# A change to a kernel

A Trainium2 kernel in Tile for eight cores. Each change is traced through the code before it is run; then its result is given, and at the end why.

## The inputs

From the reference program:

~~~python
kernel_name = 'mk_prb_d1_jaxref_r4_a5c8c1'
~~~

The reference program's inputs, by name, type and shape, before any split over the cores:

~~~text
L0_attn_x: bfloat16 [8, 1024, 256]
L0_attn_Wq: bfloat16 [256, 1024]
L0_attn_bq: bfloat16 [1024]
L0_attn_Wkv: bfloat16 [256, 256]
L0_attn_bkv: bfloat16 [256]
L0_attn_Wo: bfloat16 [1024, 256]
L0_ffn_W_r: bfloat16 [256, 256]
L0_ffn_W_k: bfloat16 [256, 256]
L0_ffn_W_v: bfloat16 [256, 256]
L0_ffn_mu_r: bfloat16 [256]
L0_ffn_mu_k: bfloat16 [256]
~~~

## The kernel

This version passes the check below. Lines that stand in the diff are not repeated here, as marked.

~~~python
import math
import numpy as np
import concourse.bass as bass
import concourse.tile as tile
from concourse import mybir
from concourse.kernels.custom_comms.operand import get_peer_info
from concourse.kernels.custom_comms.mesh import tile_mesh_allgather_device
from concourse.libnrt import ArmIdentity
BF16 = mybir.dt.bfloat16
I32 = mybir.dt.int32
F32 = mybir.dt.float32
ACTF = mybir.ActivationFunctionType
ALU = mybir.AluOpType
PE, ACT, DVE, POOL, SP = (
    mybir.EngineType.PE,
    mybir.EngineType.Activation,
    mybir.EngineType.DVE,
    mybir.EngineType.Pool,
    mybir.EngineType.SP,
)
T, E, H, D = 1024, 256, 8, 128
NT = T // 128
SCALE = 1.0 / math.sqrt(D)
# ... lines 24 to 31 stand in the diff
    pos = np.arange(T, dtype=np.float32)[:, None]
    inv = np.exp(-math.log(10000.0) * np.arange(0, D, 2, dtype=np.float32) / D).astype(np.float32)
    ang = pos * inv[None, :]
    pe = np.zeros((T, D), np.float32)
# ... lines 36 to 41 stand in the diff
def kernel(tc: tile.TileContext, ins: dict, outs: list) -> None:
    import ml_dtypes
    nc = tc.nc
    out = outs[0]
    x = ins["L0_attn_x"][0]
    cores = _core_table()
    pe_np = _pe_table().astype(ml_dtypes.bfloat16)
    pe_dram = nc.inline_tensor(pe_np, name="pe_table")
    from contextlib import ExitStack
    with ExitStack() as es:
        cst = es.enter_context(tc.sbuf_pool(name="cst", bufs=1))
        wrk = es.enter_context(tc.sbuf_pool(name="wrk", bufs=2))
        pts = es.enter_context(tc.sbuf_pool(name="pts", bufs=8))
        ps_s = es.enter_context(tc.psum_pool(name="ps_s", bufs=2))
        ps_o = es.enter_context(tc.psum_pool(name="ps_o", bufs=2))
        ps_m = es.enter_context(tc.psum_pool(name="ps_m", bufs=2))
        x_sb = cst.tile([128, NT, E], BF16, name="x_sb")
        xr_ = x.rearrange("(t p) e -> p t e", p=128)
        wkv = cst.tile([128, 2, 256], BF16, name="wkv")
        wq = cst.tile([128, 2, H * D], BF16, name="wq")
        pe = cst.tile([128, T], BF16, name="pe")
        rows = cst.tile([16, 128], BF16, name="rows")
        bv = cst.tile([128, D], BF16, name="bv")
        wffn = cst.tile([128, 3, 2, 256], BF16, name="wffn")
        wo = cst.tile([128, H, E], BF16, name="wo")
        eps_t = cst.tile([128, 1], F32, name="eps_t")
        nc.vector.memset(eps_t[:], EPS)
        scr = cst.tile([128, 2], F32, name="scr")
        nc.sync.dma_start(out=x_sb[:, 0:2, :], in_=xr_[:, 0:2, :])
        nc.sync.dma_start(out=x_sb[:, 2:4, :], in_=xr_[:, 2:4, :])
        nc.sync.dma_start(out=wkv[:], in_=ins["L0_attn_Wkv"].rearrange("(c p) n -> p c n", p=128))
        nc.sync.dma_start(out=wq[:], in_=ins["L0_attn_Wq"].rearrange("(c p) n -> p c n", p=128))
        nc.sync.dma_start(out=pe[:], in_=pe_dram[:, :])
        nc.sync.dma_start(out=x_sb[:, 4:8, :], in_=xr_[:, 4:8, :])
        for i, nme in enumerate(("L0_ffn_W_r", "L0_ffn_W_k", "L0_ffn_W_v")):
            nc.sync.dma_start(out=wffn[:, i], in_=ins[nme].rearrange("(c p) n -> p c n", p=128))
        nc.sync.dma_start(out=wo[:], in_=ins["L0_attn_Wo"].rearrange("(h d) e -> d h e", d=D))
        nc.scalar.activation(scr[:, 0:1], eps_t[:], ACTF.Sqrt)
        nc.scalar.dma_start(out=rows[0:8, :], in_=ins["L0_attn_bq"].rearrange("(h d) -> h d", d=D))
        nc.scalar.dma_start(out=rows[8:10, :], in_=ins["L0_attn_bkv"].rearrange("(c d) -> c d", d=D))
        nc.scalar.dma_start(out=rows[10:12, :], in_=ins["L0_ffn_mu_r"].rearrange("(c d) -> c d", d=128))
        nc.scalar.dma_start(out=rows[12:14, :], in_=ins["L0_ffn_mu_k"].rearrange("(c d) -> c d", d=128))
        sp_rank = nc.sync.partition_id()
        ones = cst.tile([128, 128], BF16, name="ones")
        nc.vector.memset(ones[:], 1.0)
        mhalf = cst.tile([128, 4], F32, name="mhalf")
        nc.gpsimd.memset(mhalf[:], -0.5)
        warm = cst.tile([128, 512], BF16, name="warm")
        nc.vector.memset(warm[:], 0.0)
        ident = cst.tile([128, 128], BF16, name="ident")
        nc.gpsimd.affine_select(
            out=ident[:], in_=ones[:], pattern=[[-1, 128]], compare_op=ALU.is_equal,
            fill=0.0, base=0, channel_multiplier=1,
        )
        nc.gpsimd.dma_start(out=bv[:], in_=ins["L0_attn_bkv"][D : 2 * D].partition_broadcast(128))
        xT = cst.tile([128, 2, T + 2], BF16, name="xT")
        nc.vector.memset(xT[:, :, 0:1], 0.0)
        vaug = cst.tile([128, NT, D + 1], BF16, name="vaug")
        nc.vector.memset(vaug[:, :, D : D + 1], 1.0)
        recv = []
        for i, (q0, n) in enumerate(SENDS):
            r = cst.tile([128, 8, n * E], BF16, name=f"recv{i}")
            recv.append(r)
        recs = cst.tile([128, NT * H], F32, name="recs")
        flag = cst.tile([128, 1], I32, name="flag")
        flags = cst.tile([128, 8, 1], I32, name="flags")
        mine = [cst.tile([128, n * E], BF16, name=f"mine{i}") for i, (q0, n) in enumerate(SENDS)]
        mv = cst.tile([128, NT, 2], F32, name="mv")
        rstd = cst.tile([128, NT], F32, name="rstd")
        kT = cst.tile([128, T], BF16, name="kT")
        qT = cst.tile([128, H, T], BF16, name="qT")
        y = cst.tile([128, NT, E], F32, name="y")
        wT = cst.tile([128, 3, 2, 256], BF16, name="wT")
        cols = cst.tile([128, 16], F32, name="cols")
        def warm_up(n):
            pw = ps_m.tile([128, 512], F32, name="m")
            for _ in range(n):
                nc.tensor.matmul(pw[:], warm[:, 0:128], warm[:], start=True, stop=True)
        def ln_stats(t0, n):
            for t in range(t0, t0 + n):
                st = wrk.tile([128, 6], F32, name="st", bufs=8)
                nc.vector.bn_stats(out=st[:], in_=x_sb[:, t, :])
                sts[t] = st
            for t in range(t0, t0 + n):
                nc.vector.bn_aggr(out=mv[:, t, :], in_=sts[t][:])
            if t0 < 4:
                nc.scalar.activation(rstd[:, t0 : t0 + n], mv[:, t0 : t0 + n, 1], ACTF.Sqrt, bias=eps_t[:])
            else:
                ve = wrk.tile([128, 4], F32, name="ve")
                nc.gpsimd.tensor_scalar(ve[:, 0:n], mv[:, t0 : t0 + n, 1], EPS, None, ALU.add)
                nc.gpsimd.tensor_tensor(rstd[:, t0 : t0 + n], ve[:, 0:n], mhalf[:, 0:n], ALU.pow)
        sts = {}
        def ln_norm(t0):
            if t0 < 4:
                nc.vector.reciprocal(rstd[:, t0 : t0 + 2], rstd[:, t0 : t0 + 2])
            res = []
            for t in (t0, t0 + 1):
                xn = wrk.tile([128, E], BF16, name="xn", bufs=8)
                nc.vector.tensor_scalar(
                    xn[:], x_sb[:, t, :], mv[:, t, 0:1], rstd[:, t : t + 1], ALU.subtract, ALU.mult
# ... lines 142 to 147 stand in the diff
                for c in range(2):
# ... lines 149 to 154 stand in the diff
                nc.vector.tensor_copy(xT[:, :, 1 + t0 * 128 : 1 + (t0 + 2) * 128], pt[:])
            else:
                nc.scalar.copy(out=xT[:, :, 1 + t0 * 128 : 1 + (t0 + 2) * 128], in_=pt[:])
        def bias_cols():
# ... lines 159 to 174 stand in the diff
                    nc.tensor.matmul(
                        pv[:, i, :], xT[:, c, 1 + t * 128 : 1 + (t + 1) * 128], wkv[:, c, D : 2 * D],
                        start=c == 0, stop=c == 1,
                    )
# ... lines 179 to 189 stand in the diff
                    start=c == 0, stop=c == 1 and not (on_act and hf == 0),
                )
# ... lines 192 to 202 stand in the diff
                for c in range(2):
# ... lines 204 to 213 stand in the diff
            d = wrk.tile([128, 2, 512], BF16, name="dx")
# ... lines 215 to 226 stand in the diff
            for c in range(2):
                nc.tensor.matmul(
                    pk[:], wT[:, 1, c, dc * 128 : (dc + 1) * 128], xk[:, c, :], start=c == 0, stop=c == 1
                )
# ... lines 231 to 236 stand in the diff
            for i in range(2):
                tt = tp * 2 + i
                for c in range(2):
                    nc.tensor.matmul(
                        pr[:, i, :], xr[:, c, tt * 128 : (tt + 1) * 128], wT[:, 0, c, :], start=c == 0, stop=c == 1
                    )
# ... lines 243 to 248 stand in the diff
            for i in range(2):
                tt = tp * 2 + i
                for c in range(2):
                    nc.tensor.matmul(
                        pv[:, i, :], ka[:, c, tt * 128 : (tt + 1) * 128], wT[:, 2, c, :], start=c == 0, stop=c == 1
# ... lines 254 to 259 stand in the diff
        def flag_rows():
            cl = wrk.tile([128, NT * H], F32, name="cl", bufs=1)
            nc.vector.tensor_scalar(cl[:], recs[:], REC_LO, REC_HI, ALU.max, ALU.min)
            ne = wrk.tile([128, NT * H], BF16, name="ne", bufs=1)
            nc.vector.tensor_tensor(ne[:], recs[:], cl[:], ALU.not_equal)
            return ne
        def flag_send(ne):
            pc = ps_s.tile([128, NT * H], F32, name="s")
            nc.tensor.matmul(pc[:], ones[:], ne[:], start=True, stop=True)
            with nc.allow_low_precision("row counts are small integers"):
                nc.vector.tensor_reduce(out=flag[:], in_=pc[:], axis=mybir.AxisListType.X, op=ALU.max)
            cc.remote_dma_broadcast_einops(
                flags[:], flag[:], remote_sem=cc.sems[len(SENDS)], repeat="R p f -> S p R f"
            )
        def safe_path():
            mask = cst.tile([128, 1920], F32, name="sf_mask")
            nc.gpsimd.memset(mask[:], 0.0)
            nc.gpsimd.affine_select(
                out=mask[:], in_=mask[:], pattern=[[-1, 1920]], compare_op=ALU.is_ge,
                fill=-1e30, base=896, channel_multiplier=1,
            )
            mine_all = cst.tile([128, NT * E], BF16, name="sf_mine")
            every = cst.tile([128, 8, NT * E], BF16, name="sf_every")
            with tc.For_i(0, NT, 1) as qi:
                with tc.For_i(0, H, 1) as hi:
                    sc = cst.tile([128, T], F32, name="sf_sc")
                    for c in range(2):
                        ps = ps_m.tile([128, 512], F32, name="m")
                        nc.tensor.matmul(
                            ps[:], qT[:, bass.ds(hi, 1), bass.ds(qi * 128, 128)].rearrange("p a b -> p (a b)"),
                            kT[:, c * 512 : (c + 1) * 512], start=True, stop=True,
                        )
                        nc.vector.tensor_tensor(
                            sc[:, c * 512 : (c + 1) * 512], ps[:],
                            mask[:, bass.ds(896 + c * 512 - qi * 128, 512)], ALU.add,
                        )
                    mx = cst.tile([128, 1], F32, name="sf_mx")
                    nc.vector.tensor_reduce(out=mx[:], in_=sc[:], axis=mybir.AxisListType.X, op=ALU.max)
                    nc.vector.tensor_scalar(mx[:], mx[:], -SCALE, None, ALU.mult)
                    pr = cst.tile([128, T], BF16, name="sf_p")
                    den = cst.tile([128, 1], F32, name="sf_den")
                    nc.scalar.activation(pr[:], sc[:], ACTF.Exp, bias=mx[:], scale=SCALE, accum_out=den[:])
                    nc.vector.reciprocal(den[:], den[:])
                    tp = ps_m.tile([128, NT, 128], BF16, name="m")
                    for j in range(NT):
                        nc.tensor.transpose(tp[:, j, :], pr[:, j * 128 : (j + 1) * 128], ident[:])
                    pT = cst.tile([128, NT, 128], BF16, name="sf_pT")
                    nc.vector.tensor_copy(pT[:], tp[:])
                    o = ps_m.tile([128, D], F32, name="m")
                    for j in range(NT):
                        nc.tensor.matmul(o[:], pT[:, j, :], vaug[:, j, 0:D], start=j == 0, stop=j == NT - 1)
                    on = cst.tile([128, D], BF16, name="sf_on")
                    nc.vector.tensor_scalar(on[:], o[:], den[:], None, ALU.mult)
                    to = ps_m.tile([128, 128], BF16, name="m")
                    nc.tensor.transpose(to[:], on[:], ident[:])
                    oT = cst.tile([128, 128], BF16, name="sf_oT")
                    nc.vector.tensor_copy(oT[:], to[:])
                    po = ps_m.tile([128, E], F32, name="m")
                    nc.tensor.matmul(
                        po[:], oT[:], wo[:, bass.ds(hi, 1), :].rearrange("p a b -> p (a b)"), start=True, stop=True
                    )
                    yq = y[:, bass.ds(qi, 1), :].rearrange("p a b -> p (a b)")
                    nc.vector.tensor_tensor(yq, yq, po[:], ALU.add)
            nc.vector.tensor_copy(mine_all[:], y[:].rearrange("p a b -> p (a b)"))
            tile_mesh_allgather_device(
                tc, every[:], mine_all[:], "R p f -> S p R f", replica_groups=[list(range(8))]
            )
            for t in range(NT):
                nc.sync.dma_start(
                    out=out.rearrange("b (t p) e -> p b t e", p=128)[:, :, t, :],
                    in_=every[:, :, t * E : (t + 1) * E],
                )
        with tc.collective(
            replica_groups=[list(range(8))], shared_outs=[r[:] for r in recv] + [flags[:]], sems=len(SENDS) + 1
        ) as cc:
            def send(i):
                if i < len(SENDS):
                    q0, n = SENDS[i]
                for arm in tc.SwitchCoreId([POOL]):
                    rank = arm.logical % 8
                    base = arm.logical % 128 - rank
                    me = cores[(arm.pa.node_id, arm.logical % 128)]
                    if rank == 0:
                        total = 0
                        for r in range(1, 8):
                            src = cores[(arm.pa.node_id, base + r)]
                            total += bin(get_peer_info(src, me).peer_dma_mask).count("1")
                        if i == 0:
                            cc.wait_entry_barrier(synchronizes=[])
                        else:
                            cc.wait_inc(cc.sems[i - 1], total, acquire=[recv[i - 1][:]])
                    elif i < len(SENDS):
                        tgt = cores[(arm.pa.node_id, base)]
                        info = get_peer_info(me, tgt)
                        cc.remote_dma(
                            recv[i][:, rank, :], mine[i][:], remote_sem=cc.sems[i],
                            pid=info.peer_pid, routing_id=info.peer_routing_id,
                            dma_engine_mask=info.peer_dma_mask,
                        )
                ov = out.rearrange("b (t p) e -> p b t e", p=128)
                with tc.If(sp_rank == 0, preferred_fallthrough_block=True):
                    if i < len(SENDS):
                        nc.sync.dma_start(
                            out=ov[:, 0, q0 : q0 + n, :], in_=mine[i][:].rearrange("p (t e) -> p t e", t=n)
                        )
                    if i > 0:
                        q0, n = SENDS[i - 1]
                        for t in range(n):
# ... lines 368 to 423 stand in the diff
            S_units, PV_units = [], []
            for qt in ORDER:
                nj = qt + 1
                js = [list(range(j, min(j + 2, nj))) for j in range(0, nj, 2)]
                for g in range(len(HGROUPS)):
# ... lines 429 to 444 stand in the diff
                for jj, j in enumerate(js):
                    nc.tensor.matmul(
                        s[:, jj, 0:n], kT[:, j * 128 : (j + 1) * 128],
                        qT[:, h0 : h0 + nh, qt * 128 : (qt + 1) * 128], start=True, stop=True,
                    )
                nc.scalar.activation(p[:, 0:jn, 0:n], s[:, 0:jn, 0:n], ACTF.Exp, scale=SCALE)
                if js[-1] == qt:
                    dg = p[:, jn - 1, 0:n]
                    nc.gpsimd.affine_select(
                        out=dg, in_=dg, pattern=[[0, nh], [1, 128]], compare_op=ALU.is_ge,
# ... lines 455 to 467 stand in the diff
                    for hh in range(nh):
                        nc.tensor.matmul(
# ... lines 470 to 506 stand in the diff
                if ("fv", qt // 4, qt % 4 // 2) in done:
                    finish(nc.vector, qt, po[:], y[:, qt, :])
                else:
                    nc.vector.tensor_tensor(y[:, qt, :], po[:], x_sb[:, qt, :], ALU.add)
                    projected.add(qt)
            projected = set()
            def gated(qt, t):
                if qt in projected:
                    finish(nc.gpsimd, qt, t, y[:, qt, :])
                else:
                    nc.gpsimd.tensor_tensor(y[:, qt, :], t, x_sb[:, qt, :], ALU.add)
            def finish(eng, qt, a, b):
                for i, (q0, n) in enumerate(SENDS):
                    if q0 <= qt < q0 + n:
                        k = qt - q0
                        eng.tensor_tensor(mine[i][:, k * E : (k + 1) * E], a, b, ALU.add)
                        sent[i] = sent.get(i, 0) + 1
# ... lines 524 to 539 stand in the diff
                run(("st", 2))
                run(("n", 0))
                run(("n", 2))
                nc.scalar.activation(scr[:, 1:2], eps_t[:], ACTF.Exp)
# ... lines 544 to 581 stand in the diff
                transpose_o(last, len(HGROUPS) - 1)
                flag_send(ne)
                fin(last, HGROUPS[-1][0])
            send(len(SENDS))
            cc.wait_inc(cc.sems[len(SENDS)], 16, acquire=[flags[:]])
        any_bad = cst.tile([128, 1], I32, name="any_bad")
        with nc.allow_low_precision("integer maximum of row counts"):
            nc.vector.tensor_reduce(out=any_bad[:], in_=flags[:, :, 0], axis=mybir.AxisListType.X, op=ALU.max)
        bad = nc.values_load(any_bad[0:1, 0:1])
        with tc.If(bad > 0, preferred_fallthrough_block=False):
            safe_path()
~~~

## The check

Each version is built for the chip and then run in the instruction-level simulator with its race detector on. The run must end, and the outputs must be finite and agree with the reference within bounds. A version can fail by a data race, a semaphore race, a deadlock, NaN or inf, wrong values, a read of memory that it has not written, or a refusal by the build. The simulator fills memory that was never written with NaN and refuses most reads of bytes that still belong to an earlier tile. Tile gives a tile its slot at its first write; tiles of one tag take their slots in the order in which the code first writes them, while other ready work may be reordered; a deadlock over slots is found when the kernel is built.

## Change 1, to the kernel above

~~~diff
--- before.py
+++ after.py
@@ -24,8 +24,8 @@
 EPS = 1e-5
 HGROUPS = [(0, 3), (3, 3), (6, 2)]
 REC_LO, REC_HI = 1e-25, 1e25
-ORDER = [3, 2, 4, 1, 5, 0, 6, 7]
-SENDS = [(2, 2), (4, 2), (0, 2), (6, 1), (7, 1)]
+ORDER = [1, 0, 2, 3, 4, 5, 6, 7]
+SENDS = [(0, 2), (2, 2), (4, 2), (6, 1), (7, 1)]
 def input_shard_spec():
     return {"L0_attn_x": (("core_a", "core_b", "hbm"), None, None)}
 def _pe_table():
@@ -36,6 +36,25 @@
     pe[:, 0::2] = np.sin(ang)
     pe[:, 1::2] = np.cos(ang)
     return np.ascontiguousarray(pe.T)
+class _Model:
+    HOP = 180
+    def __init__(self):
+        self.t = {"pe": 5600, "act": 5700, "dve": 5600, "pool": 3000}
+        self.ready = {}
+        self.rings = {"m": [5600, 5600], "o": [5600, 5600], "s": [5600, 5600], "on": [0] * 6, "ot": [0]}
+        self.open = {}
+    def op(self, eng, ns, *needs):
+        start = max([self.t[eng]] + [self.at(n) for n in needs])
+        self.t[eng] = start + ns
+        return start + ns + self.HOP
+    def at(self, need):
+        return need if isinstance(need, (int, float)) else self.ready.get(need, 1e12)
+    def slot(self, ring):
+        return self.rings[ring][0]
+    def take(self, ring):
+        self.rings[ring].pop(0)
+    def free(self, ring, when):
+        self.rings[ring].append(when)
 def _core_table():
     arms = [ArmIdentity(k, n=512) for k in range(512)]
     return {(a.pa.node_id, a.logical % 128): a.pa for a in arms}
@@ -142,6 +161,12 @@
                 )
                 res.append(xn)
             return res
+        def ln_model(t0, what):
+            if what == "st":
+                r = M.op("dve", 820)
+                M.ready["st", t0] = M.op("pool", 900, r)
+            else:
+                M.ready["n", t0] = M.op("dve", 520, ("st", t0))
         def ln_transpose(t0, xns):
             pt = ps_m.tile([128, 2, 256], BF16, name="m")
             for i, xn in enumerate(xns):
@@ -149,6 +174,11 @@
                     nc.tensor.transpose(
                         pt[:, c, i * 128 : (i + 1) * 128], xn[:, c * 128 : (c + 1) * 128], ident[:]
                     )
+            if t0 >= 4:
+                e = M.op("pe", 290, ("n", t0), M.slot("m"))
+                M.take("m")
+                M.ready["x", t0] = M.op("act", 480, e)
+                M.free("m", M.ready["x", t0])
             return pt
         def ln_copy(t0, pt):
             if t0 < 4:
@@ -159,16 +189,24 @@
             pt = ps_o.tile([128, 16], BF16, name="o")
             nc.tensor.transpose(pt[:, 0:14], rows[0:14, :], ident[0:14, 0:14])
             nc.scalar.copy(out=cols[:, 0:14], in_=pt[:, 0:14])
+        M = _Model()
+        started = []
         def k_half(hf):
             cs = slice(hf * 512, (hf + 1) * 512)
-            pk = (ps_m if hf else ps_s).tile([128, 512], F32, name="m" if hf else "s")
+            ring = "m" if hf else "s"
+            pk = (ps_m if hf else ps_s).tile([128, 512], F32, name=ring)
             for c in range(2):
                 nc.tensor.matmul(
                     pk[:], wkv[:, c, 0:D], xT[:, c, 1 + hf * 512 : 1 + (hf + 1) * 512], start=c == 0, stop=c == 1
                 )
             nc.vector.scalar_tensor_tensor(kT[:, cs], pk[:], cols[:, 8:9], pe[:, cs], ALU.add, ALU.add)
+            e = M.op("pe", 530, ("x", 4 * hf), ("x", 4 * hf + 2), M.slot(ring))
+            M.take(ring)
+            M.ready["k", hf] = M.op("dve", 660, e)
+            M.free(ring, M.ready["k", hf])
         def v_half(hf):
-            pv = (ps_m if hf else ps_s).tile([128, 4, D], F32, name="m" if hf else "s")
+            ring = "m" if hf else "s"
+            pv = (ps_m if hf else ps_s).tile([128, 4, D], F32, name=ring)
             for i in range(4):
                 t = hf * 4 + i
                 for c in range(2):
@@ -179,11 +217,19 @@
             nc.vector.tensor_tensor(
                 vaug[:, hf * 4 : hf * 4 + 4, 0:D], pv[:], bv[:].unsqueeze(1).to_broadcast([128, 4, D]), ALU.add
             )
+            e = M.op("pe", 550, ("x", 4 * hf), ("x", 4 * hf + 2), M.slot(ring))
+            M.take(ring)
+            M.ready["v", hf] = M.op("dve", 600, e)
+            M.free(ring, M.ready["v", hf])
         def q_half(hf, h):
             cs = slice(hf * 512, (hf + 1) * 512)
-            early = hf == 0 and h % 4 >= 2
-            pq = (ps_o if early else ps_m).tile([128, 512], F32, name="o" if early else "m")
-            on_act = h in ((1, 4, 6) if hf == 0 else (1, 3, 5, 7))
+            ring = "o" if not started and M.slot("o") < M.slot("m") else "m"
+            pq = (ps_o if ring == "o" else ps_m).tile([128, 512], F32, name=ring)
+            e = max(M.t["pe"], M.slot(ring), M.at(("x", 4 * hf)), M.at(("x", 4 * hf + 2))) + 530 + M.HOP
+            late = max(M.t["dve"], e) + 660
+            on_act = max(M.t["act"], e) + 570 + (260 if hf == 0 else 0) < late - 100
+            M.t["pe"] = e - M.HOP + (260 if on_act and hf == 0 else 0)
+            M.take(ring)
             for c in range(2):
                 nc.tensor.matmul(
                     pq[:], wq[:, c, h * D : (h + 1) * D], xT[:, c, 1 + hf * 512 : 1 + (hf + 1) * 512],
@@ -192,11 +238,16 @@
             if on_act and hf == 0:
                 nc.tensor.matmul(pq[:], ident[:], pe[:, cs], start=False, stop=True)
                 nc.scalar.activation(qT[:, h, cs], pq[:], ACTF.Identity, bias=cols[:, h : h + 1])
+                M.ready["q", hf, h] = r = M.op("act", 570, e + 260)
             elif on_act:
                 nc.scalar.activation(qT[:, h, cs], pq[:], ACTF.Identity, bias=cols[:, h : h + 1])
                 nc.gpsimd.tensor_tensor(qT[:, h, cs], qT[:, h, cs], pe[:, cs], ALU.add)
+                r = M.op("act", 570, e)
+                M.ready["q", hf, h] = M.op("pool", 1100, r)
             else:
                 nc.vector.scalar_tensor_tensor(qT[:, h, cs], pq[:], cols[:, h : h + 1], pe[:, cs], ALU.add, ALU.add)
+                M.ready["q", hf, h] = r = M.op("dve", 660, e)
+            M.free(ring, r)
         def w_transpose(i):
             pt = ps_m.tile([128, 2, 256], BF16, name="m")
             for do in range(2):
@@ -204,10 +255,11 @@
                     nc.tensor.transpose(
                         pt[:, c, do * 128 : (do + 1) * 128], wffn[:, i, do, c * 128 : (c + 1) * 128], ident[:]
                     )
-            if i == 2:
-                nc.scalar.mul(out=wT[:, i], in_=pt[:], mul=0.5)
-            else:
-                nc.scalar.copy(out=wT[:, i], in_=pt[:])
+            nc.scalar.mul(out=wT[:, i], in_=pt[:], mul=0.5 if i == 2 else 1.0)
+            e = M.op("pe", 290, M.slot("m"))
+            M.take("m")
+            M.ready["w", i] = M.op("act", 480, e)
+            M.free("m", M.ready["w", i])
         mixes, kacts, tanhs = {}, {}, {}
         def mix_d(hf):
             a = hf * 512
@@ -215,12 +267,14 @@
             nc.gpsimd.tensor_tensor(d[:], xT[:, :, 1 + a : 513 + a], xT[:, :, a : 512 + a], ALU.subtract)
             mixes[hf] = [d] + [wrk.tile([128, 2, 512], BF16, name=f"mix{i}") for i in range(2)]
             kacts[hf] = wrk.tile([128, 2, 512], BF16, name="ka")
+            M.ready["md", hf] = M.op("pool", 2070, ("x", 4 * hf), ("x", 4 * hf + 2))
         def mix(hf, i, c):
             a = hf * 512
             nc.vector.scalar_tensor_tensor(
                 mixes[hf][1 + i][:, c, :], mixes[hf][0][:, c, :], cols[:, 10 + 2 * i + c : 11 + 2 * i + c],
                 xT[:, c, a : 512 + a], ALU.mult, ALU.add,
             )
+            M.ready["mix", hf, i, c] = M.op("dve", 660, ("md", hf))
         def ffn_k(hf, dc):
             xk, ka = mixes[hf][2], kacts[hf]
             pk = ps_m.tile([128, 512], F32, name="m")
@@ -231,6 +285,11 @@
             rk = wrk.tile([128, 512], BF16, name="rk")
             nc.scalar.activation(rk[:], pk[:], ACTF.Relu)
             nc.gpsimd.tensor_tensor(ka[:, dc, :], rk[:], rk[:], ALU.mult)
+            e = M.op("pe", 530, ("w", 1), ("mix", hf, 1, 0), ("mix", hf, 1, 1), M.slot("m"))
+            M.take("m")
+            r = M.op("act", 480, e)
+            M.free("m", r)
+            M.ready["ka", hf, dc] = M.op("pool", 1100, r)
         def ffn_r(hf, tp):
             xr = mixes[hf][1]
             pr = ps_m.tile([128, 2, E], F32, name="m")
@@ -243,6 +302,10 @@
             th = wrk.tile([128, 2, E], BF16, name="th", bufs=4)
             nc.scalar.activation(th[:], pr[:], ACTF.Tanh, scale=0.5)
             tanhs[hf, tp] = th
+            e = M.op("pe", 530, ("w", 0), ("mix", hf, 0, 0), ("mix", hf, 0, 1), M.slot("m"))
+            M.take("m")
+            M.ready["th", hf, tp] = M.op("act", 480, e)
+            M.free("m", M.ready["th", hf, tp])
         def ffn_v(hf, tp):
             ka, th = kacts[hf], tanhs[hf, tp]
             pv = ps_m.tile([128, 2, E], F32, name="m")
@@ -254,6 +317,11 @@
                     )
             t = wrk.tile([128, 2, E], F32, name="gated")
             nc.vector.scalar_tensor_tensor(t[:], th[:], 1.0, pv[:], ALU.add, ALU.mult)
+            e = M.op("pe", 530, ("w", 2), ("ka", hf, 0), ("ka", hf, 1), M.slot("m"))
+            M.take("m")
+            r = M.op("dve", 600, e, ("th", hf, tp))
+            M.free("m", r)
+            M.op("pool", 1300, r)
             for i in range(2):
                 gated(hf * 4 + tp * 2 + i, t[:, i, :])
         zero_reg = nc.gpsimd.to_reg(0.0)
@@ -368,56 +436,63 @@
                             nc.sync.dma_start(
                                 out=ov[:, 1:8, q0 + t, :], in_=recv[i - 1][:, 1:8, t * E : (t + 1) * E]
                             )
-            fill = []
             done = set()
             def run(key):
                 if key in done:
-                    return 0
+                    return
                 done.add(key)
-                for dep in tasks[key][2]:
+                for dep in tasks[key][1]:
                     run(dep)
                 tasks[key][0]()
-                return tasks[key][1]
+                if key[0] in ("st", "n") and key[1] >= 4:
+                    ln_model(key[1], key[0])
             tasks = {}
-            def task(key, cost, fn, deps=()):
-                tasks[key] = (fn, cost, list(deps))
+            def task(key, fn, deps=(), needs=(), side=None):
+                tasks[key] = (fn, list(deps), list(needs), side)
             xns = {}
             for hf in range(2):
                 x01, x23 = hf * 4, hf * 4 + 2
+                xs = [("x", x01), ("x", x23)]
                 for t0 in (x01, x23):
-                    task(("st", t0), 0, lambda t0=t0: ln_stats(t0, 2))
-                    task(("n", t0), 0, lambda t0=t0: xns.__setitem__(t0, ln_norm(t0)), [("st", t0)])
-                    task(("x", t0), 512, lambda t0=t0: ln_copy(t0, ln_transpose(t0, xns[t0])), [("n", t0)])
-                task(("k", hf), 1024, lambda hf=hf: k_half(hf), [("x", x01), ("x", x23)])
-                task(("v", hf), 1024, lambda hf=hf: v_half(hf), [("x", x01), ("x", x23)])
+                    task(("st", t0), lambda t0=t0: ln_stats(t0, 2), side="dve")
+                    task(
+                        ("n", t0), lambda t0=t0: xns.__setitem__(t0, ln_norm(t0)), [("st", t0)], [("st", t0)], side="dve"
+                    )
+                    task(("x", t0), lambda t0=t0: ln_copy(t0, ln_transpose(t0, xns[t0])), [("n", t0)], [("n", t0)])
+                task(("k", hf), lambda hf=hf: k_half(hf), xs, xs)
+                task(("v", hf), lambda hf=hf: v_half(hf), xs, xs)
                 for h in range(H):
-                    task(("q", hf, h), 1024, lambda hf=hf, h=h: q_half(hf, h), [("x", x01), ("x", x23)])
-                task(("md", hf), 0, lambda hf=hf: mix_d(hf), [("x", x01), ("x", x23)])
+                    task(("q", hf, h), lambda hf=hf, h=h: q_half(hf, h), xs, xs)
+                task(("md", hf), lambda hf=hf: mix_d(hf), xs, xs, side="pool")
                 for i in range(2):
                     for c in range(2):
-                        task(("mix", hf, i, c), 0, lambda hf=hf, i=i, c=c: mix(hf, i, c), [("md", hf)])
+                        task(
+                            ("mix", hf, i, c), lambda hf=hf, i=i, c=c: mix(hf, i, c), [("md", hf)], [("md", hf)], side="dve"
+                        )
                 for dc in range(2):
-                    task(("fk", hf, dc), 1024, lambda hf=hf, dc=dc: ffn_k(hf, dc), [("w", 1), ("mix", hf, 1, 0), ("mix", hf, 1, 1)])
+                    d = [("w", 1), ("mix", hf, 1, 0), ("mix", hf, 1, 1)]
+                    task(("fk", hf, dc), lambda hf=hf, dc=dc: ffn_k(hf, dc), d, d)
                 for tp in range(2):
-                    task(("fr", hf, tp), 1024, lambda hf=hf, tp=tp: ffn_r(hf, tp), [("w", 0), ("mix", hf, 0, 0), ("mix", hf, 0, 1)])
+                    d = [("w", 0), ("mix", hf, 0, 0), ("mix", hf, 0, 1)]
+                    task(("fr", hf, tp), lambda hf=hf, tp=tp: ffn_r(hf, tp), d, d)
                     task(
-                        ("fv", hf, tp), 1024, lambda hf=hf, tp=tp: ffn_v(hf, tp),
+                        ("fv", hf, tp), lambda hf=hf, tp=tp: ffn_v(hf, tp),
                         [("w", 2), ("fk", hf, 0), ("fk", hf, 1), ("fr", hf, tp)],
+                        [("w", 2), ("ka", hf, 0), ("ka", hf, 1), ("th", hf, tp)],
                     )
             for i in range(3):
-                task(("w", i), 512, lambda i=i: w_transpose(i))
-            task("cols", 16, bias_cols)
-            ffn = lambda hf: [("fk", hf, 0), ("fk", hf, 1), ("fr", hf, 0), ("fr", hf, 1), ("fv", hf, 0), ("fv", hf, 1)]
+                task(("w", i), lambda i=i: w_transpose(i))
+            task("cols", bias_cols)
             plan = {
-                3: [("q", 0, 6), ("st", 6), ("q", 0, 7), ("w", 2), ("n", 4), ("n", 6), ("x", 4), ("x", 6)],
-                2: [("k", 1), ("v", 1)] + [("q", 1, h) for h in range(H)] + [("md", 1)],
+                1: [("st", 4), ("st", 6)],
+                0: [("w", 1), ("w", 0), ("w", 2), ("n", 4), ("n", 6), ("x", 4), ("x", 6)],
+                2: [("md", 1), ("k", 1), ("v", 1), ("q", 1, 0), ("q", 1, 1), ("q", 1, 2), ("q", 1, 3)],
+                3: [("q", 1, 4), ("q", 1, 5), ("q", 1, 6), ("q", 1, 7), ("mix", 0, 1, 0), ("mix", 0, 1, 1)],
                 4: [
-                    ("mix", 0, 1, 0), ("mix", 0, 1, 1), ("fk", 0, 0), ("mix", 0, 0, 0), ("fk", 0, 1), ("mix", 0, 0, 1),
-                    ("fr", 0, 0), ("fv", 0, 0), ("fr", 0, 1), ("fv", 0, 1),
+                    ("fk", 0, 0), ("mix", 0, 0, 0), ("fk", 0, 1), ("mix", 0, 0, 1), ("fr", 0, 0), ("fv", 0, 0),
+                    ("fr", 0, 1), ("fv", 0, 1), ("mix", 1, 1, 0), ("mix", 1, 1, 1),
                 ],
-                1: [("mix", 1, 1, 0), ("mix", 1, 1, 1)],
                 5: [("fk", 1, 0), ("mix", 1, 0, 0), ("fk", 1, 1), ("mix", 1, 0, 1), ("fr", 1, 0), ("fr", 1, 1)],
-                0: [],
                 6: [("fv", 1, 0), ("fv", 1, 1)],
                 7: [],
             }
@@ -429,16 +504,16 @@
                     us = [(qt, g, tuple(j)) for j in js]
                     S_units += [us[-1]] + us[:-1]
                     PV_units += us
-            ptile, otile, ots, onts, pos = {}, {}, {}, {}, [0]
+            ptile, otile, ots, onts = {}, {}, {}, {}
             post = []
             def emit_s(u):
                 qt, g, js = u
                 h0, nh = HGROUPS[g]
                 hf = qt // 4
                 for h in range(h0, h0 + nh):
-                    pos[0] += run(("q", hf, h))
+                    run(("q", hf, h))
                 for j in js:
-                    pos[0] += run(("k", j // 4))
+                    run(("k", j // 4))
                 s = ps_s.tile([128, 2, 512], F32, name="s")
                 p = pts.tile([128, 2, 3 * 128], BF16, name="p")
                 n, jn = nh * 128, len(js)
@@ -455,13 +530,26 @@
                         fill=zero_reg, base=0, channel_multiplier=-1,
                     )
                 ptile[u] = p
-                pos[0] += jn * n
+                e = M.op("pe", jn * n * 0.513 + 10, M.slot("s"), *s_needs(u))
+                M.take("s")
+                r = M.op("act", 70 + jn * n * 0.833, e)
+                M.free("s", r)
+                M.ready["p", u] = M.op("pool", 150 + n * 0.83, r) if js[-1] == qt else r
+            def s_needs(u):
+                qt, g, js = u
+                h0, nh = HGROUPS[g]
+                return [("q", qt // 4, h) for h in range(h0, h0 + nh)] + [("k", j // 4) for j in js]
+            def pv_needs(u):
+                return [("p", u)] + [("v", j // 4) for j in u[2]] + ([M.slot("o")] if u[2][0] == 0 else [])
             def emit_pv(u):
                 qt, g, js = u
                 h0, nh = HGROUPS[g]
+                started.append(u)
                 for j in js:
-                    pos[0] += run(("v", j // 4))
+                    run(("v", j // 4))
+                e = M.op("pe", len(js) * nh * 67, *pv_needs(u))
                 if js[0] == 0:
+                    M.take("o")
                     otile[qt, g] = ps_o.tile([128, 3, D + 1], F32, name="o")
                 o, p = otile[qt, g], ptile.pop(u)
                 for jj, j in enumerate(js):
@@ -470,37 +558,46 @@
                             o[:, hh, :], p[:, jj, hh * 128 : (hh + 1) * 128], vaug[:, j, :],
                             start=j == 0 and hh == 0, stop=j == qt, skip_group_check=True,
                         )
-                pos[0] += len(js) * nh * 129
                 if js[-1] == qt:
                     rec = recs[:, qt * H + h0 : qt * H + h0 + nh]
                     nc.vector.reciprocal(rec, o[:, 0:nh, D])
-                    on = wrk.tile([128, 3, D], BF16, name="on", bufs=3)
+                    on = wrk.tile([128, 3, D], BF16, name="on", bufs=6)
                     nc.vector.tensor_tensor(
                         on[:, 0:nh, :], o[:, 0:nh, 0:D], rec.unsqueeze(2).to_broadcast([128, nh, D]), ALU.mult
                     )
                     onts[qt, g] = on
+                    r = M.op("dve", 210, e)
+                    M.ready["on", qt, g] = r = M.op("dve", 65 + nh * 134, 0)
+                    M.free("o", r)
                     if (qt, g) == (ORDER[-1], len(HGROUPS) - 1):
                         return
-                    post.append((pos[0] + 1800, lambda: transpose_o(qt, g)))
+                    post.append((("on", qt, g), lambda: transpose_o(qt, g)))
             def transpose_o(qt, g):
                 h0, nh = HGROUPS[g]
                 if g == 0:
-                    ots[qt] = wrk.tile([128, H, 128], BF16, name="OT", bufs=3)
+                    ots[qt] = wrk.tile([128, H, 128], BF16, name="OT", bufs=6)
                 OT, on = ots[qt], onts.pop((qt, g))
                 pt = ps_m.tile([128, 3, 128], BF16, name="m")
                 for hh in range(nh):
                     nc.tensor.transpose(pt[:, hh, :], on[:, hh, :], ident[:])
                 nc.vector.tensor_copy(OT[:, h0 : h0 + nh, :], pt[:, 0:nh, :])
-                pos[0] += nh * 128
+                e = M.op("pe", nh * 69, ("on", qt, g), M.slot("m"))
+                M.take("m")
+                M.ready["OT", qt, g] = M.op("dve", 65 + nh * 67, e)
+                M.free("m", M.ready["OT", qt, g])
                 if g == len(HGROUPS) - 1 and qt != ORDER[-1]:
-                    post.append((pos[0] + 1000, lambda: fin(qt)))
+                    post.append((("OT", qt, g), lambda: fin(qt)))
             pos_ = {}
             def fin_part(qt, ha, hb):
                 if ha == 0:
                     pos_[qt] = ps_m.tile([128, E], F32, name="m")
                 for h in range(ha, hb):
                     nc.tensor.matmul(pos_[qt][:], ots[qt][:, h, :], wo[:, h, :], start=h == 0, stop=h == H - 1)
-                pos[0] += (hb - ha) * E
+                e = M.op("pe", (hb - ha) * 134, M.slot("m") if ha == 0 else 0)
+                if ha == 0:
+                    M.take("m")
+                if hb == H:
+                    M.free("m", M.op("dve", 340, e, ("OT", qt, len(HGROUPS) - 1)))
             def fin(qt, ha=0):
                 fin_part(qt, ha, H)
                 po = pos_[qt]
@@ -524,16 +621,60 @@
                         if sent[i] == n:
                             send(i)
             sent = {}
-            def drain_post(force=False):
-                again = True
-                while again:
-                    again = False
-                    for e in list(post):
-                        if force or e[0] <= pos[0]:
-                            post.remove(e)
-                            e[1]()
-                            again = True
-                            break
+            order = [(qt, key) for qt in ORDER for key in plan[qt]]
+            def due(n_pv, key_index):
+                qt, key = order[key_index]
+                us = [i for i, u in enumerate(PV_units) if u[0] == qt]
+                mine_ = [i for i, o in enumerate(order) if o[0] == qt]
+                frac = (mine_.index(key_index) + 1) / (len(mine_) + 1)
+                return n_pv >= us[0] + frac * len(us)
+            def step(si, pi):
+                now = M.t["pe"]
+                left = [i for i, o in enumerate(order) if o[1] not in done]
+                for i in left:
+                    key = order[i][1]
+                    side = tasks[key][3]
+                    if side == "dve" and M.t["dve"] + 500 <= now and all(M.at(n) <= now for n in tasks[key][2]):
+                        run(key)
+                        return si, pi
+                    if side == "pool" and M.t["pool"] + 1500 <= now and all(M.at(n) <= now for n in tasks[key][2]):
+                        run(key)
+                        return si, pi
+                for i in left:
+                    if due(pi, i):
+                        run(order[i][1])
+                        return si, pi
+                cands = []
+                for n, (need, fn) in enumerate(post):
+                    if need[0] == "on":
+                        cands.append((max(M.at(need), M.slot("m")), 0, ("post", n)))
+                    else:
+                        cands.append((max(M.at(need), M.slot("m")), 1.5, ("post", n)))
+                if si < len(S_units) and si - pi <= 5:
+                    u = S_units[si]
+                    missing = [k for k in s_needs(u) if k not in done]
+                    if missing:
+                        cands.append((max([M.slot("m")] + [M.at(n) for n in tasks[missing[0]][2]]), 2, ("run", missing[0])))
+                    else:
+                        cands.append((max([M.slot("s")] + [M.at(n) for n in s_needs(u)]), 1, ("s",)))
+                if pi < len(PV_units) and ("p", PV_units[pi]) in M.ready:
+                    cands.append((max(M.at(n) for n in pv_needs(PV_units[pi])), 2, ("pv",)))
+                for rank, i in enumerate([i for i in left if tasks[order[i][1]][3] is None][:6]):
+                    key = order[i][1]
+                    if all(d in done for d in tasks[key][1]):
+                        cands.append((max([M.slot("m")] + [M.at(n) for n in tasks[key][2]]), 4 + rank, ("run", key)))
+                best = min(cands, key=lambda c: (max(c[0], now), c[1]))[2]
+                if best[0] == "post":
+                    post.pop(best[1])[1]()
+                elif best[0] == "s":
+                    emit_s(S_units[si])
+                    si += 1
+                elif best[0] == "pv":
+                    emit_pv(PV_units[pi])
+                    pi += 1
+                else:
+                    run(best[1])
+                return si, pi
             with tc.manual_schedule(engines={PE, ACT, DVE, POOL}):
                 warm_up(9)
                 run(("st", 0))
@@ -544,38 +685,17 @@
                 run(("x", 0))
                 run(("x", 2))
                 run("cols")
+                M.ready["x", 0] = M.ready["x", 2] = 6000
                 run(("k", 0))
                 run(("md", 0))
                 for h in range(3):
                     run(("q", 0, h))
                 run(("v", 0))
-                run(("q", 0, 3))
-                emit_s(S_units[0])
-                run(("q", 0, 4))
-                emit_s(S_units[1])
-                run(("q", 0, 5))
-                run(("w", 1))
-                run(("st", 4))
-                emit_s(S_units[2])
-                run(("w", 0))
-                emit_s(S_units[3])
-                LA = 3
-                si = 4
-                seg_units = {qt: [u for u in PV_units if u[0] == qt] for qt in ORDER}
-                for qt in ORDER:
-                    items = list(plan[qt])
-                    us = seg_units[qt]
-                    for n, u in enumerate(us):
-                        k = PV_units.index(u)
-                        while si < min(len(S_units), k + LA + 1):
-                            emit_s(S_units[si])
-                            si += 1
-                        drain_post()
-                        want = (len(plan[qt]) * (n + 1) + len(us) - 1) // len(us)
-                        while len(plan[qt]) - len(items) < want:
-                            pos[0] += run(items.pop(0))
-                        emit_pv(u)
-                drain_post(True)
+                si = pi = 0
+                while pi < len(PV_units):
+                    si, pi = step(si, pi)
+                while post:
+                    post.pop(0)[1]()
                 last = ORDER[-1]
                 ne = flag_rows()
                 fin_part(last, 0, HGROUPS[-1][0])
~~~

### Trace

1. Hunks, in order.
 - `ORDER` becomes 1,0,2,3,4,5,6,7. `SENDS` becomes (0,2),(2,2),(4,2),(6,1),(7,1), so `recv` and `mine` keep the same sizes.
 - A Python class `_Model` holds engine clocks and PSUM ring times. It issues nothing.
 - `ln_model` and model calls go into `ln_transpose`, `k_half`, `v_half`, `w_transpose`, the mix and ffn functions, `emit_s`, `emit_pv`, `transpose_o` and `fin_part`.
 - `q_half` picks tag `m` or `o`, and ACT or DVE, from the model.
 - `w_transpose` uses `scalar.mul` with 1.0 or 0.5.
 - `task` loses its cost and gains `needs` and `side`. `plan` is new.
 - `on` and `OT` go from 3 to 6 bufs.
 - `drain_post` and the fixed unit loop are replaced by `due` and `step`, and the post list is flushed at the end.

2. Model bookkeeping: can `self.rings[ring][0]` meet an empty list? `m` starts with two entries. Every `M.take("m")` is followed by a `free` in the same function, except `fin_part` with `hb < H`. That happens only at the end: `fin_part(last, 0, 6)` leaves one entry, `transpose_o(last, 2)` takes and returns it, and `fin(last, 6)` reads no slot, then frees. `o` is taken at `js[0] == 0` and freed at `js[-1] == qt`. PV units of a group are contiguous, so one entry stays. `s` is taken and freed inside `emit_s`. No IndexError.

3. Can `min(cands, ...)` be empty? With `si - pi <= 5` and units left, an S or run candidate exists. With `si - pi == 6`, the PV unit at `pi` must have its p. A group has at most 4 units (qt 7: 8 blocks in pairs), S emits the diagonal first, and the group ends at most at index `pi+3`, below `si = pi+6`. Its key is therefore in `M.ready`. When S units are exhausted the same holds. A candidate always exists, and each candidate advances something, so the loop ends.

4. Leftover names: `pos[0]`, `fill`, `LA` and `drain_post` vanish. `emit_s`, `emit_pv`, `transpose_o` and `fin_part` have lost their `pos[0] +=` lines, and `run` now returns None with no remaining reader. `M` and `started` are assigned before any nested function runs. Closes.

5. Are all tasks emitted before the end? `due` fires at `us[0] + frac*len(us)` with frac below 1. For qt 6, two items give 1/3 and 2/3 of its 12 units; qt 7 has none. So ("fv",1,0) and ("fv",1,1) are forced before qt 6 ends. `run` also pulls dependencies: `("x", 4)` pulls `("n", 4)`, which pulls `("st", 4)`.

6. Slots, since PE, ACT, DVE and Pool follow written order: does any tag have more live tiles in written order than bufs?
 - `p`: live tiles equal `si - pi`, at most 6, against 8 bufs. Diagonal-first order makes release out of order, but slots come from freed tiles, and 6 is under 8.
 - `s`: written and read in one `emit_s`; 2 bufs.
 - `o`: one open group plus a preceding one being evacuated. `q_half` may use `o` only while `not started`, and its tile is read at once.
 - `m`: each tile written by a task or post is read in that same task or post. At the end, the held `fin_part` tile plus the `transpose_o` tile make 2.
 - `th`: four in all, 4 bufs. `mix0`, `mix1`, `ka`, `dx`: one per half, 2 bufs. `xn` and `st`: eight in all, 8 bufs.

7. `on` with 6 bufs: could transposes lag? A post of kind `on` has rank 0 at its ready time. A new PV group waits in the model on `M.slot("o")`, the evacuation two groups back, so pending transposes stay at a few, limited otherwise only by the `m` slot. `OT` is freed by `fin`, rank 1.5, ahead of PV at 2. Even a late transpose on PE does not itself need the blocked DVE write. No cycle is shown.

8. Post order: can `transpose_o(qt, 1)` precede g=0, which creates `ots[qt]`? `on` times come from a monotone DVE clock, all share the same m slot, and `min` keeps the first of ties. Order holds, and so does the order fin(1), fin(0), fin(2), and so on.

9. Send order, since `send(i)` on rank 0 waits `cc.sems[i - 1]` and `i == 0` holds the entry barrier: is 0,1,2,3,4 kept? send(0) needs fin(1), fin(0) and ffn_v(0,0). send(1) needs fin(3) and ffn_v(0,1). ffn_v(0,0) has the earlier or equal ready time and lower rank. send(2) needs fin(5) and comes after all qt 5 PVs, when ffn_v(0,1) has been due since qt 4. send(3) needs fin(6), after fin(5), and ffn_v(1,1), after ffn_v(1,0). send(4) needs fin(7), the last. Each `sent[i]` reaches n once. Semaphore indices and totals stay paired.

10. Values: `fin` may run before `fv`. Then `y = po + x` and `projected` gets qt, and `gated` calls `finish` with y; otherwise the reverse. Both sum po, x and gated. The key enters `done` before the body of `run`, but no `fin` runs inside `ffn_v`. The safe path would read a `y` lacking the gated term, but it runs only when a reciprocal leaves 1e-25..1e25.

11. PV accumulation: `start=j == 0 and hh == 0`. The first unit of each group has js[0] = 0, so one `first_mm` clears the bank and the other heads overwrite clear bits, as the Trainium skill's PSUM page states for disjoint columns. 3*129*4 = 1548 bytes, within one bank. In `q_half` with `on_act` and hf 0, `stop` is left to the identity matmul of `pe`, and ACT adds the bias. With hf 1, Pool adds `pe` in SBUF. The DVE branch adds both. Each branch gives q + bias + pe exactly once.

12. Operands: `nc.scalar.mul` reads PSUM bf16 and writes SBUF; legal. No Pool instruction touches PSUM: `gated` reads SBUF `t`, and `finish` with PSUM `po` uses `nc.vector`.

13. Space, with 32-byte padding. cst: main tiles 93,856, safe-path tiles 53,312, together 147,168. wrk: st 256, ve 64, xn 4096, dx 4096, mixes 8192, ka 4096, rk 2048, th 4096, gated 4096, on 4608, OT 12,288, cl and ne 384, together 48,320. pts 12,288. Total 207,776 bytes. The Trainium skill's SBUF page gives about 208 KiB usable, leaving about 5,000. It fits, though narrowly. PSUM: s 2 banks x 2, o 2, m 2, which is 8.

14. Weighing: the riskiest points are the send order, closed by the monotone post order and `due`, and the slot counts, closed for `p` by `si - pi <= 5` and for the PSUM tags by immediate evacuation; those of `on` and `OT` rest on the post ranks of step 7. The space total is narrow but under the limit. No fault was followed to a failure; the forecast is a pass.

Verdict before the run: it passes the check (chance of passing: 85 in 100).

### Result

The version passed the check.

## Why change 1 passed

A near version deadlocked:

~~~text
concourse.bass_interp.DeadlockException: Deadlock detected!
Tile OT_935 (needed by I-940, InstTensorCopy from kernel.py::583) is waiting for a slot of tag 'OT' (without tag= or offset=, a tile's tag is its name) of pool 'wrk' (bufs=4); all of that tag's slots are held by OT_457, OT_558, OT_641, OT_770.
If the tiles on a line above must be live at the same time, raise bufs= for their tag or give some of them another tag.
Core 0, ins I-958, InstReciprocal from kernel.py::563 deadlocked waiting for instruction I-940, InstTensorCopy from kernel.py::583 to start in instruction I-958
[cut]
~~~

From that version to this one:

~~~diff
--- before.py
+++ after.py
@@ -42,5 +42,5 @@
         self.t = {"pe": 5600, "act": 5700, "dve": 5600, "pool": 3000}
         self.ready = {}
-        self.rings = {"m": [5600, 5600], "o": [5600, 5600], "s": [5600, 5600], "on": [0] * 6, "ot": [0] * 4}
+        self.rings = {"m": [5600, 5600], "o": [5600, 5600], "s": [5600, 5600], "on": [0] * 6, "ot": [0]}
         self.open = {}
     def op(self, eng, ns, *needs):
@@ -576,5 +576,5 @@
                 h0, nh = HGROUPS[g]
                 if g == 0:
-                    ots[qt] = wrk.tile([128, H, 128], BF16, name="OT", bufs=4)
+                    ots[qt] = wrk.tile([128, H, 128], BF16, name="OT", bufs=6)
                 OT, on = ots[qt], onts.pop((qt, g))
                 pt = ps_m.tile([128, 3, 128], BF16, name="m")
@@ -650,5 +650,5 @@
                         cands.append((max(M.at(need), M.slot("m")), 0, ("post", n)))
                     else:
-                        cands.append((max(M.at(need), M.slot("m")), 3, ("post", n)))
+                        cands.append((max(M.at(need), M.slot("m")), 1.5, ("post", n)))
                 if si < len(S_units) and si - pi <= 5:
                     u = S_units[si]
~~~

It could most easily have broken at the `OT` slots. `transpose_o` writes a new `OT` at `g == 0`, and only the matmuls of `fin(qt)` release it. With `engines={PE, ACT, DVE, POOL}` scheduled in written order, a copy that lacks a slot holds every later DVE instruction.

In the near version `OT` had `bufs=4`, and `fin` posts ranked 3, behind S units (1) and PV units (2). Since `min` compares `max(c[0], now)` first, everything already ready ties, so the rank decides and `fin` could keep losing. The message shows the result: OT_935 waits while OT_457, OT_558, OT_641 and OT_770 hold all four slots, and a later `InstReciprocal` waits behind the `InstTensorCopy`. Likely the releasing `fin` matmuls were written after work that needs that stalled DVE.

Two printed lines keep this version right: rank `1.5` puts a ready `fin` ahead of PV, and `bufs=6` allows six `OT` tiles. Which of the two would suffice alone is not run. The model's `"ot"` ring is never taken or freed, so its edit changes nothing. The rule, that a tile's first write waits for a slot and that a cycle over slots is found while building, comes from the check section and the message.

On a chip. No chip run of this version is shown, and a pass in the simulator leaves that open.

The trace in hindsight. The forecast was right. Step 7 decided it: it named `OT`, `fin` at "rank 1.5, ahead of PV at 2", and the written-order risk, but never counted live `OT` tiles against 6.

Step 7's "Even a late transpose on PE does not itself need the blocked DVE write" does not rule out a cycle: the transpose reads an `on` written earlier, but it is issued in written order behind PE work that may wait on DVE instructions held by the blocked write. Its "rank 1.5, ahead of PV at 2" leaves out S units, which at rank 1 still go before a ready `fin`. Its "limited otherwise only by the `m` slot" leaves out the side and due tasks, which `step` runs before it looks at any post.

Step 13's "Total 207,776 bytes" recounts from the printed tiles; the passing build settles that it fits.

Step 9's "has the earlier or equal ready time and lower rank" was not derived from the model's times. The pass settles the open doubt over `OT` and `on` slots for this order.

To carry over. When a generated emission order replaces a fixed one under manual scheduling, count for each tag the most tiles live at once in written order against its bufs, and check that the releasing work cannot keep losing ties to work that needs more slots.
